# A change to a kernel

A Trainium2 kernel in raw Bass. Each change is traced through the code before it is run; then its result is given, and at the end why.

## The inputs

From the reference program:

~~~python
kernel_name = 'mk_decoder_preln_d2_seqx_r4_3b2358'
~~~

The reference program's inputs, by name, type and shape:

~~~text
x: float32 [16, 112, 512]
ctx_2048: float32 [16, 375, 512]
mask_BxSx4224_bf0: bool [16, 112, 1056]
L0_attn_weight_qkv: float32 [768, 512]
L0_attn_weight_proj: float32 [512, 512]
L0_xattn_ln_w: float32 [512]
L0_xattn_ln_b: float32 [512]
L0_xattn_wq: float32 [2048, 512]
L0_xattn_wq_scale: float32 []
L0_xattn_q_in_scale: float32 [512]
L0_xattn_wqx: float32 [2048, 512]
L0_xattn_wqx_scale: float32 []
L0_xattn_qx_in_scale: float32 [512]
L0_xattn_wk: float32 [1024, 512]
L0_xattn_wk_scale: float32 []
L0_xattn_k_in_scale: float32 [512]
L0_xattn_wv: float32 [1024, 512]
L0_xattn_wv_scale: float32 []
L0_xattn_v_in_scale: float32 [512]
L0_xattn_w_kv_x: float32 [2048, 512]
L0_xattn_qln_w: float32 [128]
L0_xattn_qln_b: float32 [128]
L0_xattn_kln_w: float32 [128]
L0_xattn_kln_b: float32 [128]
L0_xattn_qxln_w: float32 [128]
L0_xattn_qxln_b: float32 [128]
L0_xattn_kxln_w: float32 [128]
L0_xattn_kxln_b: float32 [128]
L0_xattn_wproj: float32 [512, 4096]
L0_xattn_proj_w_scale: float32 []
L0_xattn_proj_in_scale: float32 []
L0_xattn_proj_smooth: float32 [4096]
L0_ffn_gate_w: float32 [512, 8]
L0_ffn_w1: float32 [8, 512, 448]
L0_ffn_w2: float32 [8, 448, 512]
L0_ffn_w3: float32 [8, 512, 448]
L0_ffn_sw1: float32 [512, 448]
L0_ffn_sw2: float32 [448, 512]
L0_ffn_sw3: float32 [512, 448]
L0_ffn_expert_bias: float32 [8]
L1_attn_Wq: float32 [512, 512]
L1_attn_bq: float32 [512]
L1_attn_Wk: float32 [512, 512]
L1_attn_bk: float32 [512]
L1_attn_Wv: float32 [512, 512]
L1_attn_bv: float32 [512]
L1_attn_Wo: float32 [512, 512]
L1_attn_bo: float32 [512]
L1_xattn_wq: float32 [512, 512]
L1_xattn_wk: float32 [512, 512]
L1_xattn_wv: float32 [512, 512]
L1_xattn_wo: float32 [512, 512]
L1_ffn_W_up: float32 [2048, 512]
L1_ffn_W_gate: float32 [2048, 512]
L1_ffn_W_down: float32 [512, 2048]
~~~

## The kernel

This version passes the check below. Parts that the changes do not touch are left out, as marked.

~~~python
from contextlib import ExitStack
import itertools
import concourse.bass as bass
from concourse import mybir
from concourse.alu_op_type import AluOpType as ALU
F32 = mybir.dt.float32
F32R = mybir.dt.float32r
BF16 = mybir.dt.bfloat16
U16 = mybir.dt.uint16
I32 = mybir.dt.int32
ACT = mybir.ActivationFunctionType
AX = mybir.AxisListType
P = 128
B = 16
S = 112
D = 512
DC = D // P
# ... lines 18 to 20 left out
def wait(eng, sem, value):
    if isinstance(value, int) and value <= 0:
        return
    eng.wait_ge(sem, value)
# ... lines 25 to 31 left out
        mm = pe.matmul(out, a, b, start=first and n == 0, stop=last and n == len(pairs) - 1)
# ... lines 33 to 56 left out
        self.cleared = []
        self.banks = ctx.enter_context(nc.psum_tensor("bank", [P, 8, 512], F32))
        self.ps = [self.banks[:, i, :] for i in range(8)]
        self.ident = self.sb(ctx, "ident", [P, P], F32)
        self.half = self.sb(ctx, "minus_half", [P, 32], F32)
        self.eps = self.sb(ctx, "eps", [P, 32], F32)
        self.mean_var = self.sb(ctx, "mean_var", [P, B, 2], F32)
        self.rstd = self.sb(ctx, "rstd", [P, B], F32)
    def sb(self, ctx, name, shape, dt):
        return ctx.enter_context(self.nc.sbuf_tensor(name, shape, dt))
# ... lines 67 to 74 left out
        self.cleared = []
# ... lines 76 to 96 left out
def grouped_attention(k, x, following, raw, zT, mask, yrow, ahead):
    nc, ps = k.nc, k.ps
    T, GROUP = S, 4
    wq, wk, wv, wo = following.parts()
    bias_cols, bias_o = following.bias_cols, following.bias_o
    scale = 32.0 ** -0.5
# ... lines 103 to 108 left out
    with ExitStack() as ctx:
        def sb(n, shape, dt=F32):
            return k.sb(ctx, f"a1_{n}", shape, dt)
# ... lines 112 to 115 left out
        prob = sb("prob", [T, 2, 4, 4, T])
        probT = sb("probT", [T, 4, 4, T])
# ... lines 118 to 127 left out
        def tiled(bank):
            return ps[bank][:, 0:4 * T].rearrange("p (c t) -> p c t", t=T)
# ... lines 130 to 237 left out
        def _(act):
# ... lines 239 to 244 left out
            def take_unit(n):
# ... lines 246 to 248 left out
                act.activation(out[:, g % 2, m, :], ps[unit_bank(n)][:, 0:GROUP * T], ACT.Identity, scale=by,
                               bias=bias_cols[:, col:col + 1]).then_inc(s["unit_taken"], 1)
# ... lines 251 to 253 left out
            def exponential(t, r):
                act.wait_ge(s["minus_max"], 4 * t + r + 1)
                for c in range(4):
                    op = act.activation(prob[:, t % 2, r, c, :], prob[:, t % 2, r, c, :], ACT.Exp,
                                        bias=neg_max[:, r, c:c + 1], accum_out=total[:, r, c:c + 1])
                op.then_inc(s["exp_done"], 1)
# ... lines 260 to 262 left out
            def out_high(t):
                act.wait_ge(s["outT_in_psum"], t + 1)
                act.activation(oT[0][:], tiled(7), ACT.Copy).then_inc(s["out_high"], 1)
# ... lines 266 to 306 left out
        def _(dve):
            def normalise(b):
                wait(dve, s["zT_in_psum"], b - 1)
                if b >= READY:
                    dve.wait_ge(s["first_rooted"], 1 if b < 8 else 2 if b < LATE else 3)
                dve.tensor_scalar(z[:, b % 2], x[:, b, :], k.mean_var[0:T, b, 0:1], k.rstd[0:T, b:b + 1],
                                  ALU.subtract, ALU.mult).then_inc(s["z_ready"], 1)
# ... lines 314 to 334 left out
            def z_low(b):
                dve.wait_ge(s["z_high"], b + 1)
                high = zT[0][:, b // GROUP % 2, :, of_batch(b)]
                dve.tensor_tensor(zT[1][:, b // GROUP % 2, :, of_batch(b)], tiled(z_bank(b)), high.bitcast(F32),
                                  ALU.subtract).then_inc(s["z_low"], 1)
            def tops(t):
                dve.wait_ge(s["scores_in_psum"], t + 1)
                wait(dve, s["probsT_in_psum"], 4 * (t - 1))
                for r in range(4):
                    dve.tensor_tensor(prob[:, t % 2, r], tiled(r)[0:T], mask[:, None, :].to_broadcast([T, 4, T]),
                                      ALU.add).then_inc(s["scores_masked"], 1)
                    dve.wait_ge(s["scores_masked"], 4 * t + r + 1)
                    dve.tensor_reduce(neg_max[:, r], prob[:, t % 2, r], AX.X, ALU.max, negate=True)\
                        .then_inc(s["minus_max"], 1)
            def invert(t, r):
                dve.wait_ge(s["exp_done"], 4 * t + r + 2)
                wait(dve, s["probs_ready"], 4 * t)
                dve.reciprocal(inverse[:, r:r + 2], total[:, r:r + 2]).then_inc(s["inverse_ready"], 1)
            def out_low(t):
                dve.wait_ge(s["out_high"], t + 2)
                dve.tensor_tensor(oT[1][:], tiled(7), oT[0][:].bitcast(F32), ALU.subtract).then_inc(s["out_low"], 1)
            def add_out(t):
                dve.wait_ge(s["y_in_psum"], t + 2)
                dve.wait_ge(s["x_biased"], t + 1)
                dve.tensor_tensor(x[:, t, :], ps[6][0:T, :], x[:, t, :], ALU.add).then_inc(s["x_done"], 1)
# ... lines 360 to 458 left out
NT = S * B // P
QS, KS, VS, OS = (range(DC * i, DC * i + DC) for i in range(4))
# ... lines 461 to 473 left out
class HalfWeights:
# ... lines 475 to 481 left out
        self.scaled = [piece for piece in self.by_pool if self.scale_of(*piece) is not None]
# ... lines 483 to 499 left out
    def round_high(self, act, half, which):
        for i in which:
            raw, out, scale = piece_of(*self.raw, i), piece_of(*self.high, i), self.scale_of(half, i)
            act.wait_ge(self.k.weight_landed[i], 16 * (half + 1))
            if (half, i) in self.scaled:
                act.wait_ge(self.k.piece_scaled, self.scaled.index((half, i)) + 1)
                scale = None
            act.activation(out, raw, ACT.Copy, scale=1.0 if scale is None else scale).then_inc(self.k.piece_high, 1)
# ... lines 508 to 512 left out
    def low_by_dve(self, dve, half, which):
        for i in which:
            scale = self.scale_of(half, i)
# ... lines 516 to 525 left out
def normed_attention(k, name, rows, x1, inputs, io, phase, weights, arriving, products_of):
    nc, ps = k.nc, k.ps
    raw_scale, in_inverse, in_affine, smooth_inverse, proj_scale, head_ln = products_of
# ... lines 529 to 539 left out
    KT, KN = (1, S) if own else (3, KEYS // 3)
    NK = KT * KN
    H, GR = HALF_HEADS, HALF_HEADS // 2
    HS = 4 if own else 1
    NS = H // HS
    AHEAD = 2
    SLOTS = 2 if own else 3
    U = 2 + 2 * KT
    LU = 2 + KT
# ... lines 549 to 556 left out
    NV = 3 if own else 1
# ... lines 558 to 563 left out
    with ExitStack() as ctx:
        def sb(n, shape, dt=F32):
            return k.sb(ctx, f"{name}_{n}", shape, dt)
        xq = sb("xq", [P, NV, DC, P], F32R)
# ... lines 568 to 570 left out
        mv = sb("mv", [P, LU, 4, 2])
        ve = sb("ve", [P, LU, 4])
        rstd = sb("rstd", [P, LU, 4])
# ... lines 574 to 586 left out
        prob = sb("prob", [S, SLOTS, HS, NK])
        probT_rows = sb("probT", [P, 2, KT, 4 if own else 2, S])
        probT = probT_rows[0:KN]
        scaled = sb("scaled", [P, H, S])
        clipped = probT_rows[:, 0].rearrange("p j a t -> p (j a t)").bitcast(BF16).rearrange("p (h t) -> p h t", t=S) \
            if own else sb("clipped", [P, H, S], BF16)[:]
        magic = probT_rows[:, 1].rearrange("p j a t -> p (j a t)").bitcast(BF16).rearrange("p (h t) -> p h t", t=S) \
            if own else sb("magic", [P, H, S], BF16)[:]
# ... lines 595 to 782 left out
        def _(pe):
            def unit(b, n):
                bank = unit_bank(b, n)[0:unit_rows(n), :]
# ... lines 786 to 798 left out
                entry, last = next(((i, m) for i in range(b, max(b - 2, 0) - 1, -1) for m in reversed(range(U if i < b else n))
# ... lines 800 to 868 left out
            def turn_probs(b, t):
# ... lines 870 to 951 left out
        def _(act):
# ... lines 953 to 980 left out
            def take_turned(b):
                if b:
                    wait(act, s["spread_ready"], tiles(b))
                for n in range(2 * spread(b), 0 if own and spread(b) else TG):
# ... lines 985 to 990 left out
                    act.activation(out, ps[TBANK[n]][:, 0:out.shape[1]], ACT.Identity, scale=head_ln[:, at:at + 1],
                                   bias=head_ln[:, at + 1:at + 2]).then_inc(s["turned_ready"], 1)
            def exponential(b, t):
# ... lines 994 to 996 left out
                for i in range(HS):
                    h = HS * t + i
                    op = act.activation(prob[:, t % SLOTS, i, :], score_bank(t)[0:S, i * NK:(i + 1) * NK], ACT.Exp,
                                        bias=neg_max[:, h:h + 1], accum_out=total[:, h:h + 1])
# ... lines 1001 to 1072 left out
        def _(dve):
# ... lines 1074 to 1077 left out
            def measure(b, n):
                rows = unit_rows(n)
                dve.wait_ge(s["unit_in_psum"], unit_no(b, n))
                for h in range(4):
                    dve.bn_stats(stats[0:rows, n, h, :], unit_bank(b, n)[0:rows, h * P:(h + 1) * P]).then_inc(s["stat"], 1)
# ... lines 1083 to 1088 left out
            def normalise(b, n):
# ... lines 1090 to 1103 left out
            def invert(b, t):
                dve.wait_ge(s["exp_done"], NS * b + t + 1)
                dve.reciprocal(inverse[:, HS * t:HS * (t + 1)], total[:, HS * t:HS * (t + 1)]).then_inc(s["inverse"], 1)
# ... lines 1107 to 1152 left out
            def add_out(b):
                if b % GROUP == 0:
                    return
                dve.wait_ge(s["y_in_psum"], outs(b + 1))
                if own and b == 1:
                    dve.wait_ge(s["x_landed"], 16)
                tile = x[:, out_tile(b), :]
                dve.tensor_tensor(tile, ps[Y_BANK][:, :], tile, ALU.add).then_inc(s["x_done"], 1)
# ... lines 1161 to 1285 left out
SLOT = 128
SPARSE = (2 * TOKENS - EXPERTS) // SLOT + EXPERTS
SHARED = TOKENS // SLOT
LEAD = SHARED // 2 + 1
# ... lines 1290 to 1338 left out
def expert_layer(k, x, io, wt, raw, yrow, following):
    nc, ps = k.nc, k.ps
    E = EXPERTS
# ... lines 1342 to 1364 left out
    def spent(eng, n):
# ... lines 1366 to 1368 left out
        last = LEAD - 1 if j == 0 else LEAD - 1 + j
        eng.wait_ge(s[{"U": "up_in_psum", "G": "gate_in_psum", "D": "y_in_psum"}[part]], last + 1)
    with ExitStack() as ctx:
        def sb(n, shape, dt=F32):
            return k.sb(ctx, f"moe_{n}", shape, dt)
        zrow = sb("zrow", [P, ROWS, D])
        zT = sb("zT", [P, 2, 2, DC, SLOT], F32R)
# ... lines 1376 to 1383 left out
        bias = sb("bias", [S, E])
# ... lines 1385 to 1393 left out
        both = sb("both", [S, 8 + B, E])
        sums = [sb(f"sums{i}", [S, 8 + B, E]) for i in range(2)]
        before = sb("before", [S, S])
# ... lines 1397 to 1403 left out
        place = sb("place", [S, B, E])
# ... lines 1405 to 1697 left out
        def _(dve):
# ... lines 1699 to 1710 left out
            def normalise(b):
                dve.wait_ge(s["rooted"], b // 4 + 1)
                if b >= 8:
                    dve.wait_ge(s["rzT_in_psum"], b - 7)
                    dve.wait_ge(z_stored[b % 8], 16)
                dve.tensor_scalar(side[:, b % 8, :], x[:, b, :], k.mean_var[0:S, b, 0:1], k.rstd[0:S, b:b + 1],
                                  ALU.subtract, ALU.mult).then_inc(s["z_ready"], 1)
            def z_low(b):
                dve.wait_ge(s["z_high"], b + 1)
                dve.tensor_tensor(by_group(b // 4, 1)[:, :, b % 4, :],
                                  ps[b % 4][:, 0:DC * S].rearrange("p (c t) -> p c t", t=S),
                                  by_group(b // 4, 0)[:, :, b % 4, :].bitcast(F32), ALU.subtract).then_inc(s["z_low"], 1)
# ... lines 1723 to 1888 left out
def flat(t):
    return t[:].rearrange("p c n -> p (c n)")
# ... lines 1891 to 1906 left out
def wide_attention_layer(k, x, rows, io, stream, magnitudes):
    nc, ps = k.nc, k.ps
    JN, J = KEYS // 3, 3
    NK = KEYS + S
# ... lines 1911 to 1917 left out
    with ExitStack() as ctx:
        def sb(n, shape, dt=F32):
            return k.sb(ctx, f"wide_{n}", shape, dt)
        weights = [[sb(f"w{n}{i}", [P, DC, D], F32R) for i in range(2)] for n in "qkvo"]
        wq, wk, wv, wo = weights
        z = sb("z", [S, D])
        zT = [sb(f"zT{i}", [P, DC, S], F32R) for i in range(2)]
# ... lines 1925 to 1932 left out
        prob = sb("prob", [S, NK])
        probT = [sb(f"probT{i}", [JN, J + 1, S], F32R) for i in range(2)]
# ... lines 1935 to 1946 left out
        def tiled(bank):
            return ps[bank][:, 0:DC * S].rearrange("p (c t) -> p c t", t=S)
# ... lines 1949 to 2085 left out
        def _(act):
# ... lines 2087 to 2115 left out
            def out_high(b):
                act.wait_ge(s["outT_in_psum"], b + 1)
                act.activation(oT[0][:], tiled(6), ACT.Copy).then_inc(s["out_high"], 1)
# ... lines 2119 to 2161 left out
        def _(dve):
# ... lines 2163 to 2167 left out
            def normalise(b):
                wait(dve, s["zT_in_psum"], b)
                dve.tensor_scalar(z[:], x[:, b, :], k.mean_var[0:S, b, 0:1], k.rstd[0:S, bass.ts(b, 1)],
                                  ALU.subtract, ALU.mult).then_inc(s["z_ready"], 1)
            def z_low(b):
                dve.wait_ge(s["z_high"], b + 1)
                dve.tensor_tensor(zT[1][:], tiled(6), zT[0][:].bitcast(F32), ALU.subtract).then_inc(s["z_low"], 1)
            def out_low(b):
                dve.wait_ge(s["out_high"], b + 1)
                dve.tensor_tensor(oT[1][:], tiled(6), oT[0][:].bitcast(F32), ALU.subtract).then_inc(s["out_low"], 1)
# ... lines 2178 to 2199 left out
            def add_out(b):
                dve.wait_ge(s["y_in_psum"], b + 1)
                dve.tensor_tensor(x[:, b, :], ps[7][0:S, :], x[:, b, :], ALU.add).then_inc(s["x_done"], 1)
# ... lines 2203 to 2256 left out
def ternary_mlp_layer(k, x, io, stream, magnitudes):
    nc, ps = k.nc, k.ps
    GB = 4
# ... lines 2260 to 2269 left out
    with ExitStack() as ctx:
# ... lines 2271 to 2277 left out
        zT = [k.sb(ctx, f"mlp_zT{i}", [P, DC, GB * P], F32R) for i in range(2)]
# ... lines 2279 to 2291 left out
        def _(pe):
# ... lines 2293 to 2308 left out
            def step(g, one_more):
                for m in range(MC):
# ... lines 2311 to 2313 left out
                    for at, bank, sem, used in ((0, 0, "up_in_psum", "silu_ready"),
                                                (D, 2, "gate_in_psum", "h_ready")):
                        if m == 0:
                            pe.wait_ge(s["z_low"], tiles_of(g).stop)
                        if m >= 2:
                            pe.wait_ge(s[used], n - 1)
                        for c in range(DC):
                            mm = product(pe, ps[bank + m % 2][:, 0:width(g)], [signs[:, m, at + c * P:at + (c + 1) * P]],
                                         [t[:, c, 0:width(g)] for t in zT], c == 0, c == DC - 1)
# ... lines 2323 to 2334 left out
        def _(act):
            def z_high(g):
                for j in range(len(tiles_of(g))):
                    act.wait_ge(s["zT_in_psum"], GB * g + j + 1)
                    act.activation(zT[0][:, :, j * P:(j + 1) * P], ps[j].rearrange("p (c t) -> p c t", t=P),
                                   ACT.Copy).then_inc(s["z_high"], 1)
            def step(g, one_more):
                def high(m):
                    act.wait_ge(s["h_ready"], MC * g + m + 1)
                    if m >= 2:
                        act.wait_ge(s["y_in_psum"], MC * g + m - 1)
                    act.activation(hT[0][:, m % 2, 0:width(g)], h[:, m % 2, 0:width(g)], ACT.Copy).then_inc(s["h_high"], 1)
                for m in range(MC):
# ... lines 2348 to 2350 left out
                    act.activation(silu[:, m % 2, 0:width(g)], ps[m % 2][:, 0:width(g)], ACT.Silu, scale=neg_scale[:, 0:1])\
# ... lines 2352 to 2359 left out
        def _(dve):
            def normalise(g, j):
                t = GB * g + j
                wait(dve, s["zT_in_psum"], GB * (g - 1) + j + 1)
                dve.wait_ge(k.tile_rooted, t + 1)
                dve.tensor_scalar(z[:, j, :], x[:, t, :], k.mean_var[:, t, 0:1], k.rstd[:, t:t + 1],
                                  ALU.subtract, ALU.mult).then_inc(s["z_ready"], 1)
            def measure_late():
                for n, t in enumerate(LATE_TILES):
                    wait_tile(k, dve, t)
                    dve.bn_stats(stats[:, n, :], x[:, t, :]).then_inc(s["stat"], 1)
                for n, t in enumerate(LATE_TILES):
                    dve.wait_ge(s["stat"], n + 1)
                    dve.bn_aggr(k.mean_var[:, t, :], stats[:, n, :]).then_inc(s["centre"], 1)
                dve.wait_ge(s["centre"], len(LATE_TILES))
                dve.tensor_scalar(ve[:], k.mean_var[:, LATE_TILES[0]:NT, 1], EPS, None, ALU.add).then_inc(s["vareps"], 1)
            def z_low(g):
                for j in range(len(tiles_of(g))):
                    dve.wait_ge(s["z_high"], GB * g + j + 1)
                    dve.tensor_tensor(zT[1][:, :, j * P:(j + 1) * P], ps[j].rearrange("p (c t) -> p c t", t=P),
                                      zT[0][:, :, j * P:(j + 1) * P].bitcast(F32), ALU.subtract).then_inc(s["z_low"], 1)
# ... lines 2381 to 2390 left out
            def step(g, one_more):
# ... lines 2392 to 2396 left out
                for m in range(MC):
# ... lines 2398 to 2404 left out
                    if one_more and MC - 6 <= m < MC - 6 + len(tiles_of(g + 1)):
                        normalise(g + 1, m - MC + 6)
                    dve.wait_ge(s["gate_in_psum"], n + 1)
                    dve.wait_ge(s["silu_ready"], n + 1)
                    dve.scalar_tensor_tensor(out=h[:, m % 2, 0:width(g)], in0=ps[2 + m % 2][:, 0:width(g)],
                                             scalar=neg_scale[:, 1:2], in1=silu[:, m % 2, 0:width(g)], op0=ALU.mult, op1=ALU.mult).then_inc(s["h_ready"], 1)
                low(MC - 1)
                if one_more:
                    z_low(g + 1)
                dve.wait_ge(s["y_in_psum"], MC * g + MC)
                for j, t in enumerate(tiles_of(g)):
                    dve.scalar_tensor_tensor(out=x[:, t, :], in0=ps[4 + j], scalar=neg_scale[:, 2:3],
                                             in1=x[:, t, :], op0=ALU.mult, op1=ALU.add).then_inc(s["x_done"], 1)
            dve.tensor_reduce(one[:], magnitudes[:], AX.X, ALU.add).then_inc(s["sum_ready"], 1)
            for j in range(GB):
                normalise(0, j)
            dve.wait_ge(s["total_in_psum"], 1)
            dve.tensor_scalar(mean[:], ps[7][:, 0:3], 1.0 / (D * HIDDEN), 1e-8, ALU.mult, ALU.add)\
                .then_inc(s["mean_ready"], 1)
            dve.wait_ge(s["mean_ready"], 1)
            dve.tensor_scalar(neg_scale[:], mean[:], -1.0, None, ALU.mult).then_inc(s["scale_ready"], 1)
            dve.tensor_scalar(half[:, 0, :], mean[:], 0.5, None, ALU.mult).then_inc(s["scale_ready"], 1)
            dve.tensor_scalar(half[:, 1, :], mean[:], -0.5, None, ALU.mult).then_inc(s["scale_ready"], 1)
            dve.wait_ge(s["scale_ready"], 3)
            sign(0)
            z_low(0)
# ... lines 2431 to 2433 left out
        def _(pool):
            pool.wait_ge(s["vareps"], 1)
            pool.tensor_tensor(k.rstd[:, LATE_TILES[0]:NT], ve[:], k.half[:, 0:len(LATE_TILES)], ALU.pow)\
                .then_inc(k.tile_rooted, len(LATE_TILES))
        @block.sync
        def _(sp):
# ... lines 2440 to 2449 left out
            for t in range(NT):
                sp.wait_ge(s["x_done"], t + 1)
# ... lines 2452 to 2456 left out
def open_first_layer(k, io, place, xt, w, wo, mask, mask4, ident16, zeros, cols, products_of):
    nc = k.nc
    raw_scale, in_inverse, in_affine, smooth_inverse, proj_scale, head_ln = products_of
    names = ("cols_landed", "weight_high", "weight_low", "stat", "centre", "vareps", "rooted", "made", "masked",
# ... lines 2461 to 2467 left out
    with ExitStack() as ctx:
        raw = place[:].rearrange("p c n -> p (c n)")[:, 0:1024 * len(pieces)].rearrange("p (i n) -> p i n", n=1024)
# ... lines 2470 to 2473 left out
        def _(sp):
            rows = io["x_by_position"].rearrange("(t p) d -> p t d", p=P)
            for i, (a, b) in enumerate(ROW_PARTS):
                sp.dma_start(xt[:, a:b, :], rows[:, a:b, :]).then_inc(row_landed[i], 16)
# ... lines 2478 to 2481 left out
        def _(pool):
# ... lines 2483 to 2493 left out
            for i, (a, b) in enumerate(ROW_PARTS):
                pool.wait_ge(s["vareps"], i + 1)
                pool.tensor_tensor(k.rstd[:, a:b], ve[:, a:b], k.half[:, 0:b - a], ALU.pow).then_inc(s["rooted"], 1)
            pool.wait_ge(s["rooted"], len(ROW_PARTS))
# ... lines 2498 to 2504 left out
        def _(dve):
# ... lines 2506 to 2510 left out
            for i, (a, b) in enumerate(ROW_PARTS):
                dve.wait_ge(row_landed[i], 16)
                for t in range(a, b):
                    dve.bn_stats(stats[:, t, :], xt[:, t, :]).then_inc(s["stat"], 1)
                for t in range(a, b):
                    dve.wait_ge(s["stat"], t + 1)
                    dve.bn_aggr(k.mean_var[:, t, :], stats[:, t, :]).then_inc(s["centre"], 1)
                dve.wait_ge(s["centre"], b)
                dve.tensor_scalar(ve[:, a:b], k.mean_var[:, a:b, 1], EPS, None, ALU.add).then_inc(s["vareps"], 1)
# ... lines 2520 to 2525 left out
            dve.tensor_tensor(raw_scale[:], cols[:, IN_SCALE:IN_SCALE + 16].rearrange("p (v c) -> p v c", c=DC),
                              cols[:, W_SCALE:W_SCALE + 4, None].to_broadcast([P, 4, DC]), ALU.mult)\
                .then_inc(s["products"], 1)
            dve.reciprocal(smooth_inverse[:], cols[:, SMOOTH:SMOOTH + 32]).then_inc(s["products"], 1)
            dve.tensor_tensor(proj_scale[:], cols[:, PROJ_SCALE:PROJ_SCALE + 1],
                              cols[:, PROJ_SCALE + 1:PROJ_SCALE + 2], ALU.mult).then_inc(s["products"], 1)
            dve.tensor_copy(head_ln[:], cols[:, HEAD_LN:HEAD_LN + 8]).then_inc(s["products"], 1)
            dve.wait_ge(s["products"], 1)
            for part, at in zip(in_affine, (LN_W, LN_W + DC)):
                dve.tensor_tensor(part[:], in_inverse[:].rearrange("p (v c) -> p v c", c=DC),
                                  cols[:, None, at:at + DC].to_broadcast([P, 4, DC]), ALU.mult).then_inc(s["products"], 1)
            dve.wait_ge(s["products"], 7)
            for n in (0, 4):
                dve.tensor_scalar(head_ln[:, n:n + 2], head_ln[:, n:n + 2], P ** -0.5, None, ALU.mult)\
# ... lines 2540 to 2543 left out
def first_layer(k, io, weights, in_place, xt, x1, xq, wqkv, wo, mask4, ident16, in_affine, zeros):
    nc, ps = k.nc, k.ps
    T = P
# ... lines 2547 to 2559 stand in the diff
        neg_max = sb("neg_max", [T, 4, 4])
        total = sb("total", [T, 4, 4])
        inverse = sb("inverse", [T, 4, 4])
        oT = [sb(f"oT{i}", [P, DC, T], F32R) for i in range(2)]
        stats = sb("stats", [T, 6])
        mv = sb("mv", [T, NT, 2])
        ve = sb("ve", [T, NT])
        rstd = sb("rstd", [T, NT])
# ... lines 2568 to 2575 stand in the diff
            return ps[bank][:, 0:4 * T].rearrange("p (c t) -> p c t", t=T)
        def part(w, c, cols):
            return [h[:, c, cols] for h in w]
        def strip(n):
# ... lines 2580 to 2585 left out
        def _(sp):
            def store_inputs(t):
                sp.wait_ge(s["rounded"], 4 * t + 4)
                sp.dma_start(io["xq_dram"][:, :, t, :], xq_cross[:, t % 2]).then_inc(k.xq_stored[t % 2], 16)
            sp.dma_start(k.zs_dram.rearrange("(t p) d -> p t d", p=P),
                         zeros[:, None, :].to_broadcast([P, SPARSE, D])).then_inc(s["cleared"], 16)
            for which in (QS, KS, VS):
                weights.load(sp, weight_pieces(io, 0), which)
            for t in range(NT):
                sp.wait_ge(s["x_done"], t + 1)
                sp.dma_start(x1[:, 8 * t:8 * t + 8, :].rearrange("b s d -> s b d"), xt[:, t, :]).then_inc(k.x_stored, 16)
# ... lines 2597 to 2600 left out
            sp.wait_ge(s["cleared"], 16)
        @block.gpsimd
        def _(pool):
            def root(t):
                pool.wait_ge(s["vareps"], t + 1)
                pool.tensor_tensor(rstd[:, t:t + 1], ve[:, t:t + 1], k.half[:, 0:1], ALU.pow).then_inc(s["rooted"], 1)
            def lower(t):
                pool.wait_ge(s["minus_max"], t + 1)
                pool.tensor_tensor(prob[:], prob[:], neg_max[:, :, :, None].to_broadcast([T, 4, 4, NEAR]), ALU.add)\
                    .then_inc(s["lowered"], 1)
            def divide(t):
                pool.wait_ge(s["inverse_ready"], t + 1)
                pool.tensor_tensor(prob[:], prob[:], inverse[:, :, :, None].to_broadcast([T, 4, 4, NEAR]), ALU.mult)\
# ... lines 2614 to 2621 stand in the diff
                if t < NT:
                    lower(t)
                    divide(t)
                if 3 <= t:
                    add_magic(t - 3)
        @block.tensor
        def _(pe):
            def transpose_z(t):
                pe.wait_ge(s["z_ready"], t + 1)
                wait(pe, s["kv_taken"], t)
                for c in range(DC):
                    mm = pe.transpose(tiled(5)[:, c, :], z[:, c * P:(c + 1) * P], k.ident[:])
                mm.then_inc(s["zT_in_psum"], 1)
            def project_qkv(t):
                pe.wait_ge(s["z_low"], t + 1)
                wait(pe, s["k_ready"], t)
                for bank, cols, sem in ((4, slice(0, D), "q_in_psum"), (5, slice(D, D + 2 * P), "kv_in_psum")):
                    for c in range(DC):
                        mm = product(pe, ps[bank][:, 0:cols.stop - cols.start], part(zT, c, slice(0, T)),
                                     part(wqkv, c, cols), c == 0, c == DC - 1)
                    mm.then_inc(s[sem], 1)
            def transpose_q(t):
                pe.wait_ge(s["q_taken"], t + 1)
                wait(pe, s["scaled"], 4 * (t - 3))
                for c in range(DC):
                    mm = pe.transpose(tiled(6)[:, c, :], q[:, c * P:(c + 1) * P], k.ident[:])
                mm.then_inc(s["qT_in_psum"], 1)
            def transpose_k(t):
                pe.wait_ge(s["kv_taken"], t + 1)
                pe.transpose(ps[4][:, 0:T], kv[:, t % 3, 0:P], k.ident[:]).then_inc(s["kT_in_psum"], 1)
            def scores(t):
                pe.wait_ge(s["q_ready"], t + 1)
                pe.wait_ge(s["k_ready"], t + 1)
                wait(pe, s["out_low"], t - 1)
# ... lines 2656 to 2662 left out
            def project_out(t):
                pe.wait_ge(s["out_low"], t + 1)
                wait(pe, s["x_done"], t)
                for c in range(DC):
                    mm = product(pe, ps[7], part(oT, c, slice(0, T)), part(wo, c, slice(0, D)), c == 0, c == DC - 1)
                mm.then_inc(s["y_in_psum"], 1)
            def weigh_values(t):
                pe.wait_ge(s["probsT_ready"], t + 1)
                pe.wait_ge(s["scores_turned"], min(t + 2, NT))
                wait(pe, s["out_low"], t)
                for r in range(4):
                    for j in range(4):
                        mm = pe.matmul(ps[j][strip(r), 0:4 * NEAR], kv[strip(j), t % 3, P + 32 * r:P + 32 * r + 32],
                                       probT[strip(j), t % 2, r].rearrange("p c t -> p (c t)"), start=True, stop=True)
                mm.then_inc(s["outT_in_psum"], 1)
            def transpose_z2(t):
# ... lines 2679 to 2686 stand in the diff
            transpose_q(0)
            transpose_k(0)
            transpose_z(1)
            for t in range(NT + 3):
# ... lines 2691 to 2700 left out
                if t + 1 < NT:
                    transpose_q(t + 1)
                    transpose_k(t + 1)
                if t + 2 < NT:
# ... lines 2705 to 2710 stand in the diff
            def take_q(t):
                act.wait_ge(s["q_in_psum"], t + 1)
                act.activation(q[:], ps[4], ACT.Copy, scale=32.0 ** -0.5).then_inc(s["q_taken"], 1)
            def take_kv(t):
                act.wait_ge(s["kv_in_psum"], t + 1)
                wait(act, s["outT_in_psum"], t - 2)
                act.activation(kv[:, t % 3, :], ps[5][:, 0:2 * P], ACT.Copy).then_inc(s["kv_taken"], 1)
            def take_qT(t):
                act.wait_ge(s["qT_in_psum"], t + 1)
                act.activation(qT[:], tiled(6), ACT.Copy).then_inc(s["q_ready"], 1)
            def take_kT(t):
                act.wait_ge(s["kT_in_psum"], t + 1)
                act.activation(kT[:], ps[4][:, 0:T], ACT.Copy).then_inc(s["k_ready"], 1)
            def exponential(t):
                act.wait_ge(s["lowered"], t + 1)
                flat = prob[:].rearrange("p r c t -> p (r c t)")
                act.activation(flat, flat, ACT.Exp).then_inc(s["exp_done"], 1)
            def out_high(t):
                act.wait_ge(s["outT_in_psum"], t + 1)
                act.activation(in_strips(oT[0]), heads_of_strips(), ACT.Copy).then_inc(s["out_high"], 1)
            def scale_inputs(t, v):
                act.wait_ge(s["z2T_in_psum"], t + 1)
                wait(act, s["shifted"], t - 1)
                for c in range(DC):
                    op = act.activation(y[:, t % 2, v, c * T:(c + 1) * T].rearrange("p (b i) -> p b i", b=B),
# ... lines 2736 to 2774 stand in the diff
            def turn_scores(t):
                dve.wait_ge(s["scores_in_psum"], t + 1)
                wait(dve, s["probsT_ready"], t)
                dve.transpose(prob[:].rearrange("p r c t -> p r (c t)"), near_scores).then_inc(s["scores_turned"], 1)
            def tops(t):
                dve.wait_ge(s["scores_turned"], t + 1)
                dve.tensor_reduce(neg_max[:], prob[:], AX.X, ALU.max, negate=True).then_inc(s["minus_max"], 1)
            def invert(t):
                dve.wait_ge(s["exp_done"], t + 1)
                dve.tensor_reduce(total[:], prob[:], AX.X, ALU.add).then_inc(s["summed"], 1)
                dve.wait_ge(s["summed"], t + 1)
                dve.reciprocal(inverse[:], total[:]).then_inc(s["inverse_ready"], 1)
            def turn_probs(t):
                dve.wait_ge(s["divided"], t + 1)
                wait(dve, s["outT_in_psum"], t - 1)
                dve.transpose(probT[:, t % 2].rearrange("p r c t -> p (r c t)"), prob[:].rearrange("p r c t -> p (r c t)"))\
                    .then_inc(s["probsT_ready"], 1)
            def out_low(t):
                dve.wait_ge(s["out_high"], t + 1)
                dve.tensor_tensor(in_strips(oT[1]), heads_of_strips(), in_strips(oT[0]).bitcast(F32), ALU.subtract)\
                    .then_inc(s["out_low"], 1)
            def add_out(t):
                dve.wait_ge(s["y_in_psum"], t + 1)
                dve.tensor_tensor(xt[:, t, :], ps[7], xt[:, t, :], ALU.add).then_inc(s["x_done"], 1)
            def measure(t):
                dve.wait_ge(s["x_done"], t + 1)
                dve.bn_stats(stats[:], xt[:, t, :]).then_inc(s["stat"], 1)
                dve.wait_ge(s["stat"], t + 1)
                dve.bn_aggr(mv[:, t, :], stats[:]).then_inc(s["centre"], 1)
# ... lines 2804 to 2816 stand in the diff
                dve.wait_ge(s["scaled"], 4 * t + 4)
# ... lines 2818 to 2831 stand in the diff
                for v in parts:
                    if v < 3:
                        out = xq[:, v].rearrange("p b c s -> p c b s")[:, :, :, 8 * t:8 * t + 8]
                    else:
# ... lines 2836 to 2876 stand in the diff
    return raw, k.sb(ctx, f"{name}_low", shape, F32R)
def decoder(nc, io):
    with ExitStack() as top:
        k = Core(nc, top)
        constants(k)
        x1 = nc.dram_tensor("x_after_L0_attention", (B, S, D), F32, kind="Internal").ap()
        xq_dram = nc.dram_tensor("L0_quantised_inputs", (P, B, NT, DC * 8), BF16, kind="Internal").ap()
        io["xq_dram"] = xq_dram
        k.x2 = nc.dram_tensor("x_after_L0_cross_attention", (TOKENS, D), F32, kind="Internal").ap()
        k.zs_dram = nc.dram_tensor("expert_rows", (SPARSE * SLOT, D), F32, kind="Internal").ap()
# ... lines 2887 to 2892 stand in the diff
                ("raw_scale", [P, 4, DC]), ("in_inverse", [P, 16]), ("smooth_inverse", [P, 32]),
                ("proj_scale", [P, 1]), ("head_ln", [P, 8]))]
            products_of.insert(2, [k.sb(cross, n, [P, 4, DC], F32) for n in ("in_factor", "in_offset")])
            x = rows[0:S]
            w_raw, w_low = raw_and_low(k, cross, "w", [P, DC, 2048])
            with ExitStack() as place:
                a0_qkv = [k.sb(place, f"a0_qkv{i}", [P, DC, 768], F32R) for i in range(2)]
                z, q = (k.sb(place, f"a0_{n}", [P, D], F32) for n in ("z", "q"))
                zT = [k.sb(place, f"a0_zT{i}", [P, DC, P], F32R) for i in range(2)]
# ... lines 2902 to 2907 stand in the diff
            weights = HalfWeights(k, (w_raw, wo_raw), (w, wo), (w_low, wo_low), products_of[0], products_of[4])
            with ExitStack() as place:
                cross_inputs = (k.sb(place, "cross_xq_raw", [P, DC * P], BF16), k.sb(place, "cross_ctx_raw", [P, DC, KEYS], F32))
            with ExitStack() as ctx:
                xq = k.sb(ctx, "xq_self", [P, 3, B, DC, S], BF16)
                with ExitStack() as first:
                    mask4 = k.sb(first, "a0_mask4", [P, 4 * NEAR], BF16)
                    ident16 = k.sb(first, "a0_ident16", [P, P], BF16)
                    zeros = k.sb(first, "a0_zeros", [P, D], F32)
                    with ExitStack() as stage:
# ... lines 2918 to 2924 stand in the diff
            with ExitStack() as ctx:
                k.sb(ctx, "cross_xq_place", [P, DC * P], BF16)
                k.sb(ctx, "cross_ctx_place", [P, DC, KEYS], F32)
                normed_attention(k, "cross", rows, x1, xq_dram, io, "cross", weights, cross_inputs, products_of)
# ... lines 2929 to 2931 left out
        with ExitStack() as place:
            wt = k.sb(place, "moe_wt", [P, 4, 2, HC * D], F32R)
        with ExitStack() as place:
            zT = [k.sb(place, f"a1_zT{i}", [P, 2, DC, 4 * S], F32R) for i in range(2)]
        stream = k.sb(top, "stream", [P, 4 * DC * D], F32)
        with ExitStack() as seam:
# ... lines 2938 to 2943 left out
            second_attention_layer(k, x, io, stream, zT, raw, yrow, following)
# ... lines 2945 to 2950 left out
def kernel(**inputs):
# ... lines 2952 to 2998 left out
    io = {n: nc.dram_tensor(f"in_{n}", v.shape, _mybir.dt.from_np(v.dtype), kind="ExternalInput").ap()
# ... lines 3000 to 3005 left out
~~~

## The check

Each version is built for the chip and then run in the instruction-level simulator with its race detector on. The run must end, and the outputs must be finite and agree with the reference within bounds. A version can fail by a data race, a semaphore race, a deadlock, NaN or inf, wrong values, a read of memory that it has not written, or a refusal by the build. The simulator fills memory that was never written with NaN and refuses most reads of bytes that still belong to an earlier tile.

## Change 1, to the kernel above

~~~diff
--- before.py
+++ after.py
@@ -2547,13 +2547,13 @@
     names = ("z_ready", "zT_in_psum", "z_high", "z_low", "q_in_psum", "kv_in_psum", "q_taken", "kv_taken",
              "qT_in_psum", "kT_in_psum", "q_ready", "k_ready", "scores_in_psum", "minus_max", "exp_done",
              "scores_turned", "lowered", "summed", "inverse_ready", "divided", "probsT_ready", "outT_in_psum", "out_high",
-             "out_low", "y_in_psum", "x_done", "cleared", "stat", "centre", "vareps", "rooted",
+             "out_low", "y_in_psum", "x_done", "cleared", "stat", "centre", "vareps", "rooted", "z_centre", "z2_centre",
              "z2_ready", "z2T_in_psum", "scaled", "clipped", "exponent", "magic", "shifted", "rounded")
     s = {n: k.sem(f"a0_{n}") for n in names}
     with ExitStack() as ctx:
         def sb(n, shape, dt=F32):
             return k.sb(ctx, f"a0_{n}", shape, dt)
-        z, q, zT, prob, probT = in_place
+        z, q, zT, prob, probT, shifted1, magic1 = in_place
         kv = sb("kv", [T, 3, 2 * P])
         qT = sb("qT", [P, DC, T])
         kT = sb("kT", [P, T])
@@ -2568,8 +2568,10 @@
         z2 = zeros
         y = sb("y", [P, 2, 4, DC * T], BF16)
         xq_cross = sb("xq_cross", [P, 2, B, DC * 8], BF16)
-        magic = sb("magic", [P, 4, DC * T], BF16)
-        shifted = sb("shifted", [P, 4, DC * T])
+        magic = [sb("magic", [P, 4, DC * T], BF16), magic1]
+        shifted = [sb("shifted", [P, 4, DC * T]), shifted1]
+        z_centre = sb("z_centre", [T, NT])
+        z2_centre = sb("z2_centre", [T, NT])
         near_scores = k.banks[:, 0:4, 0:4 * NEAR]
         block = ctx.enter_context(nc.Block())
         def tiled(bank):
@@ -2614,8 +2616,8 @@
                     .then_inc(s["divided"], 1)
             def add_magic(t):
                 pool.wait_ge(s["magic"], t + 1)
-                wait(pool, s["rounded"], 4 * t)
-                pool.tensor_tensor(shifted[:], y[:, t % 2], magic[:], ALU.add).then_inc(s["shifted"], 1)
+                wait(pool, s["rounded"], 4 * t - 4)
+                pool.tensor_tensor(shifted[t % 2][:], y[:, t % 2], magic[t % 2][:], ALU.add).then_inc(s["shifted"], 1)
             for t in range(NT + 2):
                 if t >= 2:
                     root(t - 2)
@@ -2679,8 +2681,9 @@
                 pe.wait_ge(s["z2_ready"], t + 1)
                 pe.wait_ge(s["q_ready"], min(t + 4, NT))
                 wait(pe, s["scaled"], 4 * t)
-                for c in range(DC):
-                    mm = pe.transpose(tiled(6)[:, c, :], z2[:, c * P:(c + 1) * P], k.ident[:])
+                for bank in (6, 5) if t >= NT - 3 else (6,):
+                    for c in range(DC):
+                        mm = pe.transpose(tiled(bank)[:, c, :], z2[:, c * P:(c + 1) * P], k.ident[:])
                 mm.then_inc(s["z2T_in_psum"], 1)
             transpose_z(0)
             project_qkv(0)
@@ -2705,6 +2708,18 @@
                     transpose_z(t + 2)
         @block.scalar
         def _(act):
+            def normalise(t):
+                act.wait_ge(s["z_centre"], 1)
+                wait(act, s["zT_in_psum"], t)
+                act.activation(z[:], xt[:, t, :], ACT.Identity, scale=k.rstd[:, t:t + 1], bias=z_centre[:, t:t + 1])\
+                    .then_inc(s["z_ready"], 1)
+            def normalise_twice(t):
+                act.wait_ge(s["z2_centre"], t + 1)
+                if t == 0:
+                    act.wait_ge(s["cleared"], 16)
+                wait(act, s["z2T_in_psum"], t)
+                act.activation(z2[:], xt[:, t, :], ACT.Identity, scale=rstd[:, t:t + 1], bias=z2_centre[:, t:t + 1])\
+                    .then_inc(s["z2_ready"], 1)
             def z_high(t):
                 act.wait_ge(s["zT_in_psum"], t + 1)
                 act.activation(zT[0][:], tiled(5), ACT.Copy).then_inc(s["z_high"], 1)
@@ -2736,39 +2751,56 @@
                                         tiled(6)[:, c, :].rearrange("p (i b) -> p b i", b=B), ACT.Identity,
                                         scale=in_affine[0][:, v, c:c + 1], bias=in_affine[1][:, v, c:c + 1])
                 op.then_inc(s["scaled"], 1)
+            normalise(0)
             z_high(0)
+            normalise(1)
             take_q(0)
             take_kv(0)
             take_qT(0)
             take_kT(0)
             z_high(1)
-            for t in range(NT + 3):
+            for t in range(NT - 1):
                 if t >= 3:
                     scale_inputs(t - 3, 1)
                     scale_inputs(t - 3, 2)
-                if 1 <= t < NT + 1:
+                if t >= 1:
                     out_high(t - 1)
                 if t >= 3:
                     scale_inputs(t - 3, 3)
-                if t < NT:
-                    exponential(t)
-                if t + 1 < NT:
-                    take_q(t + 1)
-                    take_kv(t + 1)
-                    take_qT(t + 1)
-                    take_kT(t + 1)
+                exponential(t)
+                if t + 2 < NT:
+                    normalise(t + 2)
+                take_q(t + 1)
+                take_kv(t + 1)
+                take_qT(t + 1)
+                take_kT(t + 1)
+                if t >= 2:
+                    normalise_twice(t - 2)
                 if t + 2 < NT:
                     z_high(t + 2)
-                if t >= NT:
-                    weights.round_high(act, 0, (QS, KS, VS)[t - NT])
-                if 2 <= t < NT + 2:
+                if t >= 2:
                     scale_inputs(t - 2, 0)
+            out_high(NT - 2)
+            scale_inputs(NT - 4, 1)
+            scale_inputs(NT - 4, 2)
+            exponential(NT - 1)
+            scale_inputs(NT - 4, 3)
+            normalise_twice(NT - 3)
+            scale_inputs(NT - 3, 0)
+            scale_inputs(NT - 3, 1)
+            out_high(NT - 1)
+            weights.round_high(act, 0, QS[0:2])
+            normalise_twice(NT - 2)
+            scale_inputs(NT - 2, 0)
+            scale_inputs(NT - 2, 1)
+            weights.round_high(act, 0, QS[2:4])
+            normalise_twice(NT - 1)
+            scale_inputs(NT - 1, 0)
+            scale_inputs(NT - 1, 1)
+            weights.round_high(act, 0, KS)
+            weights.round_high(act, 0, VS)
         @block.vector
         def _(dve):
-            def normalise(t):
-                wait(dve, s["zT_in_psum"], t)
-                dve.tensor_scalar(z[:], xt[:, t, :], k.mean_var[:, t, 0:1], k.rstd[:, t:t + 1],
-                                  ALU.subtract, ALU.mult).then_inc(s["z_ready"], 1)
             def z_low(t):
                 dve.wait_ge(s["z_high"], t + 1)
                 dve.tensor_tensor(zT[1][:], tiled(5), zT[0][:].bitcast(F32), ALU.subtract).then_inc(s["z_low"], 1)
@@ -2804,13 +2836,17 @@
                 dve.wait_ge(s["centre"], t + 1)
                 dve.tensor_scalar(ve[:, t:t + 1], mv[:, t, 1:2], 1.0 + EPS, EPS * EPS, ALU.mult, ALU.add)\
                     .then_inc(s["vareps"], 1)
-            def normalise_twice(t):
+            def centre_twice(t):
                 dve.wait_ge(s["rooted"], t + 1)
-                if t == 0:
-                    dve.wait_ge(s["cleared"], 16)
-                wait(dve, s["z2T_in_psum"], t)
-                dve.tensor_scalar(z2[:], xt[:, t, :], mv[:, t, 0:1], rstd[:, t:t + 1], ALU.subtract, ALU.mult)\
-                    .then_inc(s["z2_ready"], 1)
+                dve.scalar_tensor_tensor(out=z2_centre[:, t:t + 1], in0=mv[:, t, 0:1], scalar=-1.0,
+                                         in1=rstd[:, t:t + 1], op0=ALU.mult, op1=ALU.mult).then_inc(s["z2_centre"], 1)
+            def scale_inputs(t, v):
+                dve.wait_ge(s["z2T_in_psum"], t + 1)
+                for c in range(DC):
+                    op = dve.tensor_scalar(y[:, t % 2, v, c * T:(c + 1) * T].rearrange("p (b i) -> p b i", b=B),
+                                           tiled(5)[:, c, :].rearrange("p (i b) -> p b i", b=B),
+                                           in_affine[0][:, v, c:c + 1], in_affine[1][:, v, c:c + 1], ALU.mult, ALU.add)
+                op.then_inc(s["scaled"], 1)
             def flat(a):
                 return a.rearrange("p v n -> p (v n)")
             def shift(t):
@@ -2818,14 +2854,16 @@
                 yt = flat(y[:, t % 2])
                 dve.tensor_scalar(yt, yt, FP8_MAX, -FP8_MAX, ALU.min, ALU.max).then_inc(s["clipped"], 1)
                 dve.wait_ge(s["clipped"], t + 1)
-                dve.tensor_scalar(flat(magic[:]).bitcast(U16), yt.bitcast(U16), 0x7F80, 0x7F80,
+                mt = flat(magic[t % 2][:])
+                dve.tensor_scalar(mt.bitcast(U16), yt.bitcast(U16), 0x7F80, 0x7F80,
                                   ALU.bitwise_and, ALU.bitwise_and).then_inc(s["exponent"], 1)
                 dve.wait_ge(s["exponent"], t + 1)
-                dve.tensor_scalar(flat(magic[:]), flat(magic[:]), 2.0 ** -6, 1.5 * 2.0 ** 20, ALU.max, ALU.mult)\
+                dve.tensor_scalar(mt, mt, 2.0 ** -6, 1.5 * 2.0 ** 20, ALU.max, ALU.mult)\
                     .then_inc(s["magic"], 1)
             def add_last_magic():
+                last = (NT - 1) % 2
                 dve.wait_ge(s["magic"], NT)
-                dve.tensor_tensor(flat(shifted[:]), flat(y[:, (NT - 1) % 2]), flat(magic[:]), ALU.add)\
+                dve.tensor_tensor(flat(shifted[last][:]), flat(y[:, last]), flat(magic[last][:]), ALU.add)\
                     .then_inc(s["shifted"], 1)
             def round_back(t, parts):
                 dve.wait_ge(s["shifted"], t + 1)
@@ -2836,41 +2874,60 @@
                         wait(dve, k.xq_stored[t % 2], 16 * (t // 2))
                         out = xq_cross[:, t % 2].rearrange("p b (c s) -> p c b s", s=8)
                     dve.tensor_tensor(out,
-                                      shifted[:, v].rearrange("p (c b s) -> p c b s", b=B, s=8),
-                                      magic[:, v].rearrange("p (c b s) -> p c b s", b=B, s=8),
+                                      shifted[t % 2][:, v].rearrange("p (c b s) -> p c b s", b=B, s=8),
+                                      magic[t % 2][:, v].rearrange("p (c b s) -> p c b s", b=B, s=8),
                                       ALU.subtract).then_inc(s["rounded"], 1)
-            normalise(0)
+            dve.scalar_tensor_tensor(out=z_centre[:], in0=k.mean_var[:, 0:NT, 0], scalar=-1.0, in1=k.rstd[:, 0:NT],
+                                     op0=ALU.mult, op1=ALU.mult).then_inc(s["z_centre"], 1)
             z_low(0)
-            normalise(1)
             turn_scores(0)
-            for t in range(NT + 4):
-                if t + 1 < NT:
-                    z_low(t + 1)
-                if 2 <= t < NT + 2:
+            for t in range(NT - 1):
+                z_low(t + 1)
+                if t >= 2:
                     measure(t - 2)
-                if t + 2 < NT:
-                    normalise(t + 2)
-                if t < NT:
-                    tops(t)
+                tops(t)
                 if t >= 4:
-                    round_back(t - 4, range(4) if t - 4 < NT - 1 else (2, 3))
-                if 1 <= t < NT + 1:
+                    round_back(t - 4, range(4))
+                if t >= 1:
                     out_low(t - 1)
-                if t < NT:
-                    invert(t)
-                if 2 <= t < NT + 2:
-                    normalise_twice(t - 2)
-                if 3 <= t < NT + 3:
+                invert(t)
+                if t >= 2:
+                    centre_twice(t - 2)
+                if t >= 3:
                     shift(t - 3)
-                if t - 3 == NT - 1:
-                    add_last_magic()
-                    round_back(NT - 1, (0, 1))
-                if 1 <= t < NT + 1:
+                if t >= 1:
                     add_out(t - 1)
-                if t < NT:
-                    turn_probs(t)
-                if t + 1 < NT:
-                    turn_scores(t + 1)
+                turn_probs(t)
+                turn_scores(t + 1)
+            tops(NT - 1)
+            measure(NT - 3)
+            out_low(NT - 2)
+            round_back(NT - 5, range(4))
+            centre_twice(NT - 3)
+            invert(NT - 1)
+            shift(NT - 4)
+            turn_probs(NT - 1)
+            add_out(NT - 2)
+            scale_inputs(NT - 3, 2)
+            scale_inputs(NT - 3, 3)
+            measure(NT - 2)
+            out_low(NT - 1)
+            round_back(NT - 4, range(4))
+            centre_twice(NT - 2)
+            shift(NT - 3)
+            add_out(NT - 1)
+            measure(NT - 1)
+            scale_inputs(NT - 2, 2)
+            scale_inputs(NT - 2, 3)
+            round_back(NT - 3, range(4))
+            centre_twice(NT - 1)
+            shift(NT - 2)
+            scale_inputs(NT - 1, 2)
+            scale_inputs(NT - 1, 3)
+            round_back(NT - 2, range(4))
+            shift(NT - 1)
+            add_last_magic()
+            round_back(NT - 1, range(4))
 def raw_and_low(k, ctx, name, shape):
     with ExitStack() as place:
         raw = k.sb(place, f"{name}_raw", shape, F32)
@@ -2887,6 +2944,9 @@
         with ExitStack() as place:
             k.sb(place, "x_tiles", [P, NT, D], F32)
             k.full_tile = k.sb(place, "full_tile", [P, HALF_HEADS, P], F32R)
+        with ExitStack() as place:
+            k.sb(place, "first_x_tiles", [P, NT, D], F32)
+            magic1 = k.sb(place, "a0_magic1", [P, 4, DC * P], BF16)
         rows = k.sb(top, "x", [P, B, D], F32)
         with ExitStack() as cross:
             products_of = [k.sb(cross, n, shape, F32) for n, shape in (
@@ -2902,6 +2962,7 @@
                 a0_o = [k.sb(place, f"a0_o{i}", [P, DC, D], F32R) for i in range(2)]
                 prob = k.sb(place, "a0_prob", [P, 4, 4, NEAR], F32)
                 probT = k.sb(place, "a0_probT", [P, 2, 4, 4, NEAR], F32)
+                shifted1 = k.sb(place, "a0_shifted1", [P, 4, DC * P], F32)
             w = k.sb(cross, "w", [P, DC, 2048], F32R)
             wo = k.sb(cross, "wo", [P, HALF_HEADS, D], F32R)
             wo_raw, wo_low = raw_and_low(k, cross, "wo", [P, HALF_HEADS, D])
@@ -2918,7 +2979,7 @@
                         mask = k.sb(stage, "a0_mask", [P, P], F32)
                         cols = k.sb(stage, "cols", [P, COLUMNS], F32)
                         open_first_layer(k, io, w_raw, rows[:, 0:NT, :], a0_qkv, a0_o, mask, mask4, ident16, zeros, cols, products_of)
-                    first_layer(k, io, weights, (z, q, zT, prob, probT), rows[:, 0:NT, :], x1, xq, a0_qkv, a0_o,
+                    first_layer(k, io, weights, (z, q, zT, prob, probT, shifted1, magic1), rows[:, 0:NT, :], x1, xq, a0_qkv, a0_o,
                                 mask4, ident16, products_of[2], zeros)
                 k.next_stage()
                 normed_attention(k, "self", rows, x1, xq, io, "self", weights, cross_inputs, products_of)
~~~

### Trace

1. Hunks in order, with NT = 112*16/128 = 14:
   - Two semaphores are added: `z_centre` and `z2_centre`. `in_place` gains `shifted1` and `magic1`.
   - `magic` and `shifted` become two-slot lists. `z_centre` and `z2_centre` tiles [128,14] are added.
   - Pool `add_magic` uses slot t%2 and waits `rounded` 4t-4.
   - `transpose_z2` also writes bank 5 for t = 11, 12, 13.
   - ACT takes over `normalise` and `normalise_twice`. Its loop ends at t = 12 and a straight tail follows.
   - DVE computes the centres and gets `scale_inputs` for v = 2, 3 of t = 11..13. It also has a straight tail.
   - `round_back` and `add_last_magic` use slots.
   - `magic1` is placed over the end of `rows`. `shifted1` is placed after `probT`.

2. Placement of `magic1`. `first_x_tiles` takes 14*512*4 = 28672 bytes and `magic1` takes 4*512*2 = 4096, which ends at 32768, the size of `rows`. It covers `rows[:, 14:16]`, while the layer gets `rows[:, 0:NT, :]`. `k.full_tile` shares those bytes, and no printed line of this layer uses it. No overlap is found with `xt`.

3. Placement of `shifted1`. `a0_qkv` takes 24576, z and q 4096, zT 4096 (32768 so far), `a0_o` 16384 (49152), `prob` 2048 and `probT` 4096 with NEAR = 32 (55296), and `shifted1` 8192 (63488). Over them lie w (32768), wo and wo_raw. HALF_HEADS is left out; 8 fits the unit layout (1024 q + 512 k + 512 v = 2048). The three then total 65536, so `shifted1` stays inside and lands in the wo_raw region. Does anything load wo_raw during this layer? The printed SP lines load only QS, KS, VS, into `w_raw`. `round_high` of those writes w, bytes 0 to 32768, which excludes `shifted1`. SP lines 2597-2600 are left out.

4. Are z, zT and `a0_qkv` dead when `round_high(QS[0:2])` writes w? It follows `out_high(13)` on ACT. ACT has by then passed `q_in_psum` 14, `kv_in_psum` 14 and `qT_in_psum` 14, so PE has finished reading zT, the weights and q. z was last read by `transpose_z(13)`, seen in `z_high(13)`. Closed by those waits.

5. First trips. DVE writes the `z_centre` tile and increments to 1. ACT `normalise(0)` waits for 1, then `z_high(0)`. `normalise(1)` waits `zT_in_psum` 1, so z has been read. PE `transpose_z(1)` needs `z_ready` 2 and `kv_taken` 1, both supplied. The removed DVE waits are `zT_in_psum` t, `cleared` 16 and `z2T_in_psum` t, and all three reappear on ACT. `rooted` remains in `centre_twice`, and `z2_centre` carries it to ACT. `x_done` reaches ACT the same way through `measure`.

6. Middle trip, t = 6. ACT runs `scale_inputs(3, 1..3)`, `exponential(6)`, `normalise(8)` (needs `zT_in_psum` 8, from PE's trip 5), the takes of 7, `normalise_twice(4)`, then `z_high(8)`. `normalise_twice(4)` needs `z2_centre` 5, from DVE after `invert(6)`, which needs only `exp_done` 7. Pool's `root(4)` needs `measure(4)`, earlier on DVE. No circle.

7. Slots at the same trip. `shift(3)` overwrites `magic[1]`, read by `add_magic(1)` and `round_back(1)`. DVE ran `round_back(1)` in trip 5 after `shifted` 2, and before `shift(3)` writes `magic[1]` DVE waits `clipped` 4, the increment of a DVE instruction later than those reads. It also passed `round_back(2)`, which needs `shifted` 3. Pool `add_magic(3)` writes `shifted[1]` after `rounded` 8, that is after t = 0 and 1. For t = 2 the wait is 4, the reads of t = 0. The new constant is exact.

8. DVE's `scale_inputs` drops ACT's wait on `shifted` t-1. Can Pool still be reading that y slot? For t = 11 the slot is y[1], last read by `add_magic(9)`. DVE has run `round_back(9)`, which waits `shifted` 10. For t = 12, `round_back(10)` gives 11. For t = 13, `round_back(11)` gives 12. All three precede in DVE's tail. DVE's earlier clip and mask of that slot were covered by the `clipped` and `exponent` waits.

9. Bank 5 in `transpose_z2(11)`: its last readers are `z_low(13)` and `take_kv(13)`. PE waits `q_ready` 14, and `take_qT(13)` follows `take_kv(13)` on ACT, a strict FIFO. PE itself waited `kv_taken` 14 in `transpose_k(13)` and `z_low` 14 in `project_qkv(13)`. For t = 12 and 13 the wait `scaled` 4t includes DVE's reads of bank 5. ACT reads bank 6 and DVE bank 5, so there is no bank conflict. The increment sits on the last transpose, and PE completes in program order.

10. `scaled` now has two incrementing engines. Could 48 be met early? Tile 11 gives two from ACT and two from DVE. The first increment for tile 12 needs `z2T_in_psum` 13, which needs `scaled` 48. So 48, 52 and 56 each need all four; every waiter uses multiples of 4. `shifted` 14 comes from DVE after it has seen 13.

11. Tail for deadlock. The PE trip order is left out, but the old ACT order (`scale_inputs(t-2, 0)`, then `out_high(t-1)` in the next trip) already requires `transpose_z2(t-3)` before `project_out(t-1)`.
    - ACT: `out_high(12)`, `scale(10,1)`, `scale(10,2)`, `exponential(13)`, `scale(10,3)`, `normalise_twice(11)`.
    - DVE: `tops(13)`, `measure(11)`, `out_low(12)`, `round_back(9)`, `centre_twice(11)`, `invert(13)`, `shift(10)`, `turn_probs(13)`, `add_out(12)`. Pool needs `vareps` 12 before `lower(13)`, and `measure(11)` gives it.
    - `scale(11,2)` on DVE needs `z2T_in_psum` 12, for which PE needs `z2_ready` 12 and `scaled` 44. Both are there. `weigh_values(13)` needs `probsT_ready` 14 and `out_low` 13, both there.
    - `shift(11)` needs 48. `add_magic(11)` needs `rounded` 40, from `round_back(9)`. `add_magic(12)` needs 44, from `round_back(10)`. Pool ends at `add_magic(12)`, and DVE does number 13.
    - `round_back(10)` still precedes `add_out(13)` and follows `add_out(12)`, as before, so the unseen SP store order meets the same sequence.

12. Operands. `scalar_tensor_tensor` uses SBUF inputs with an immediate. DVE `tensor_scalar` reads one PSUM input and two fp32 [P,1] scalars and writes bf16 to SBUF. ACT Identity takes [P,1] scale and bias. All are legal, and DVE's mult-then-add order is the affine. x*rstd - mean*rstd differs only by fp32 rounding. The tail covers `round_back` 9..13 with all four parts, 56 in total, matching `store_inputs`.

13. Forecast. Every new access closes on a printed line. The riskiest is DVE overwriting y without its own `shifted` wait, closed by the `round_back` before each. The remaining doubt is the unseen SP lines and users of the shared bytes. A pass is expected.

Verdict before the run: it passes the check (chance of passing: 84 in 100).

### Result

The version passed the check. It also gave the right result on a Trainium2 chip.

## Why change 1 passed

A near version failed with a data race:

~~~text
PsumBankConflict: PSUM bank conflict (core 0): Activation READ(bank) and the earlier DVE READ(bank) both use PSUM bank 6, partitions 0-31, and nothing orders them: the earlier instruction is DVE instruction #290 and engine Activation is only synchronized with DVE instructions through #275.
[cut]
~~~

From that version to this one:

~~~diff
--- before.py
+++ after.py
@@ -2682,6 +2682,7 @@
                 pe.wait_ge(s["q_ready"], min(t + 4, NT))
                 wait(pe, s["scaled"], 4 * t)
-                for c in range(DC):
-                    mm = pe.transpose(tiled(6)[:, c, :], z2[:, c * P:(c + 1) * P], k.ident[:])
+                for bank in (6, 5) if t >= NT - 3 else (6,):
+                    for c in range(DC):
+                        mm = pe.transpose(tiled(bank)[:, c, :], z2[:, c * P:(c + 1) * P], k.ident[:])
                 mm.then_inc(s["z2T_in_psum"], 1)
             transpose_z(0)
@@ -2844,5 +2845,5 @@
                 for c in range(DC):
                     op = dve.tensor_scalar(y[:, t % 2, v, c * T:(c + 1) * T].rearrange("p (b i) -> p b i", b=B),
-                                           tiled(6)[:, c, :].rearrange("p (i b) -> p b i", b=B),
+                                           tiled(5)[:, c, :].rearrange("p (i b) -> p b i", b=B),
                                            in_affine[0][:, v, c:c + 1], in_affine[1][:, v, c:c + 1], ALU.mult, ALU.add)
                 op.then_inc(s["scaled"], 1)
~~~

The easiest place to break was the split of one tile's input scaling over two engines. For tiles 11, 12 and 13, ACT runs `scale_inputs` for v = 0 and 1 while DVE runs it for v = 2 and 3. Both wait on the same `z2T_in_psum`, and nothing orders one engine's reads against the other's.

The Trainium skill's PSUM page states the deciding rule: two engines may not access one bank in one 32-partition quadrant at once, reads against reads included. The near version transposed only into `tiled(6)` and let DVE read `tiled(6)` too. Its message names ACT and DVE reads of bank 6, partitions 0-31. The pair is likely the two `scale_inputs` reads of one tile, since the next tile's transpose waits `scaled` 4t, which includes DVE's two increments.

This version writes the transpose twice, `for bank in (6, 5) if t >= NT - 3 else (6,)`, and DVE reads `tiled(5)`. Bank 5 is free by then: PE has waited `z_low` 14 and `kv_taken` 14, and `q_ready` 14 comes later still. Later rewrites of either bank wait `scaled` 48 and 52. The increment sits on the last transpose into bank 5, and matmuls complete in program order, so it covers both banks.

The trace in hindsight. The forecast was right. Step 9 decided it: it set ACT on bank 6 and DVE on bank 5, and named the waits that free bank 5. It gave the separate banks one sentence, and step 13 called the y slot the riskiest access, while the near run broke on the bank. Steps 3 and 11 rested on left-out lines: the values of HALF_HEADS and NEAR, the rest of the SP block and PE's trip order. The pass settles that none of these breaks the simulated run, and the chip run gave the right result as well.

To carry over. When work on one PSUM tile is split between ScalarE and VectorE behind one shared wait, check that each engine reads its own bank or its own 32-partition quadrants, or that a wait orders one engine after the other, even if both only read, and that every earlier reader of an added bank is waited for before the TensorE write.
